# A change to a kernel

A Trainium2 kernel in raw Bass. Each change is traced through the code before it is run; then its result is given, and at the end why.

## The inputs

The reference program's inputs, by name, type and shape:

~~~text
x: float32 [3125, 128]
src: int32 [100000]
dst: int32 [100000]
edge_type_8: int32 [100000]
L0_gnn_weight: float32 [4, 128, 128]
L0_gnn_w_ih: float32 [384, 128]
L0_gnn_w_hh: float32 [384, 128]
L0_gnn_b_ih: float32 [384]
L0_gnn_b_hh: float32 [384]
L1_gnn_W0: float32 [128, 128]
L1_gnn_b0: float32 [128]
L1_gnn_W1: float32 [128, 128]
L1_gnn_b1: float32 [128]
L2_gnn_weight: float32 [8, 128, 128]
L2_gnn_self_weight: float32 [128, 128]
L3_gnn_W_in: float32 [128, 256]
L3_gnn_b_in: float32 [256]
L3_gnn_router_W: float32 [3, 512, 8]
L3_gnn_router_b: float32 [3, 8]
L3_gnn_weak_W: float32 [3, 4, 256, 256]
L3_gnn_weak_b: float32 [3, 4, 256]
L3_gnn_strong_W1: float32 [3, 4, 256, 512]
L3_gnn_strong_b1: float32 [3, 4, 512]
L3_gnn_strong_W2: float32 [3, 4, 512, 256]
L3_gnn_strong_b2: float32 [3, 4, 256]
L3_gnn_conf_W: float32 [3, 256, 1]
L3_gnn_conf_b: float32 [3, 1]
L3_gnn_W_out: float32 [256, 128]
L3_gnn_b_out: float32 [128]
~~~

## The kernel

This version passes the check below. Parts that the changes do not touch are left out, as marked.

~~~python
from contextlib import ExitStack
import numpy as np
import concourse.bass as bass
from concourse import mybir
dt = mybir.dt
F32, F16, BF16, F8 = dt.float32, dt.float16, dt.bfloat16, dt.float8e4
I32, U16, U8 = dt.int32, dt.uint16, dt.uint8
ALU = mybir.AluOpType
ACT = mybir.ActivationFunctionType
# ... lines 10 to 19 stand in the diff
def build_program(nc, x, src, dst, et, g_w, g_ih, g_hh, g_bih, g_bhh, c_w0, c_b0, c_w1, c_b1,
                  r_w, r_self, m_win, m_bin, m_rw, m_rb, m_ww, m_wb, m_w1, m_b1, m_w2, m_b2,
                  m_cw, m_cb, m_wout, m_bout, out):
    N, D = x.shape
    E = src.shape[0]
    NT = -(-N // P)
    NP = NT * P
    TAIL = N - (NT - 1) * P
    NW = -(-N // WN)
    NG = -(-NW // GW)
    NWP = NG * GW
    NC = NWP * WN
    U = SLOTS * GW
# ... lines 33 to 39 stand in the diff
    EC = E // EP
# ... lines 41 to 47 left out
    done = {k: top.enter_context(nc.semaphore(f"done_{k}")) for k in ("pe", "dve", "act", "pool")}
    count = {k: 0 for k in done}
    def tick(k, inst):
        count[k] += 1
        inst.then_inc(done[k], 1)
        return done[k], count[k]
    seen = {k: {} for k in engines}
    def need(k, *tokens):
        for t in tokens:
            if t is None:
                continue
            if isinstance(t, list):
                need(k, *t)
                continue
            sem, value = t
            if seen[k].get(sem.name, 0) < value:
                engines[k].wait_ge(sem, value)
                seen[k][sem.name] = value
    slots = {}
    def dma(k, name, out_, in_, **kw):
        if name not in slots:
            slots[name] = [top.enter_context(nc.semaphore(f"dma_{name}")), 0]
        s = slots[name]
        engines[k].dma_start(out_, in_, **kw).then_inc(s[0], 16)
        s[1] += 16
        return s[0], s[1]
    def gather(name, out_, table, idx):
# ... lines 75 to 77 left out
        nc.gpsimd.indirect_dma_start(out=out_, out_offset=None, in_=table,
                                     in_offset=bass.IndirectOffsetOnAxis(ap=idx, axis=0)).then_inc(s[0], 16)
        s[1] += 16
        return s[0], s[1]
    def V(inst):
        return tick("dve", inst)
    def S(inst):
        return tick("act", inst)
    def G(inst):
        return tick("pool", inst)
    def T(inst):
        return tick("pe", inst)
    def scope():
        return ExitStack()
    made = []
    def sbuf(ctx, name, shape, dtype):
        made.append(name)
        return ctx.enter_context(nc.sbuf_tensor(f"{name}_{len(made)}", shape, dtype))
    def barrier():
        nc.all_engine_barrier()
    vec, act, pool, pe, sp = nc.vector, nc.scalar, nc.gpsimd, nc.tensor, nc.sync
# ... lines 99 to 101 left out
    pd = nc.dram_tensor("packed_counts", (NP, NP), I32).ap()
    sd = nc.dram_tensor("packed_sym", (NP, NP), I32).ap()
    deg_row = nc.dram_tensor("deg_row", (N,), F32).ap()
# ... lines 105 to 112 left out
    xpark = nc.dram_tensor("x_parked", (P, NT * D), F32).ap()
    bank = [top.enter_context(nc.psum_tensor(f"bank{i}", [P, BANK], F32)) for i in range(8)]
    A = sbuf(top, "counts", [P, NT, NC], F8)
    ident = sbuf(top, "ident", [P, P], F32)
    ones_bf = sbuf(top, "ones_bf", [P, 1], BF16)
# ... lines 118 to 120 left out
    xn = sbuf(top, "x_nodes", [P, NT, D], F32)
    t_ones = V(vec.memset(ones_f[:], 1.0))
    t_onesb = V(vec.memset(ones_bf[:], 1.0))
# ... lines 124 to 129 left out
    t_x = [dma("sp", "x_tail", xn[0:TAIL, NT - 1, :], x[full:N, :])]
    for i0 in range(0, NT - 1, 4):
        t_x.append(dma("sp", f"x_{i0}", xn[:, i0:i0 + 4, :],
                       x[i0 * P:(i0 + 4) * P, :].rearrange("(i p) f -> p i f", p=P)))
    with scope() as c1:
        thr = sbuf(c1, "thr", [P, WB], F32)
        row = sbuf(c1, "row", [P, WB], I32)
        with scope() as c0:
# ... lines 138 to 164 left out
            t_lb = dma("sp", "last_in", lastb[:], bass.AP(last_dram.tensor, 0, [[0, P], [1, NLG]]))
# ... lines 166 to 175 left out
            barrier()
# ... lines 177 to 179 left out
        with scope() as c0:
# ... lines 181 to 186 left out
            def v(inst):
                need("dve", V(inst))
# ... lines 189 to 213 left out
            free = [None] * 8
# ... lines 215 to 232 left out
            barrier()
        HC = 2 * WCOL
        cols = sbuf(c1, "cols", [P, HC, U], BF16)
# ... lines 236 to 250 stand in the diff
        strip_free = [None, None]
        strip_tok = []
        packed_out = []
        for g in range(NG):
            q = g % 2
            sc = [scal[:, i, g].rearrange("p j w -> p (j w)")[:, None, :] for i in range(3)]
# ... lines 257 to 260 left out
            t_oh = V(vec.tensor_tensor(oh_w[q][:], oh_s[q][:], sc[2].to_broadcast([P, P, U]), ALU.mult))
            need("pe", t_oh)
# ... lines 263 to 269 stand in the diff
            for w in range(GW):
                ab = AB[w // 4]
# ... lines 272 to 278 stand in the diff
                ho = bank[hk][:, (w % 2) * HC:(w % 2 + 1) * HC]
                for j in range(SLOTS):
# ... lines 281 to 285 left out
                    t_h = pe.matmul(ho, oh_w[q][:, :, u], oh_c[q][:, :, u], start=(j == 0), stop=(j == SLOTS - 1))
# ... lines 287 to 295 left out
                if w % 4 == 3:
                    need("act", t_pa)
# ... lines 298 to 330 stand in the diff
        return ap[0:full, :].rearrange("(i p) f -> p i f", p=P), ap[full:N, :]
    bank_free = [None] * 8
    scale_tmp = {}
    fast = True
    def feature_pair(ctx, name, width=D):
# ... lines 336 to 341 stand in the diff
    def now(k):
        return done[k], count[k]
    def v(inst):
        t_ = V(inst)
        need("dve", t_)
        return t_
# ... lines 348 to 352 left out
        return P if i < NT - 1 else TAIL
# ... lines 354 to 390 stand in the diff
            need("act", T(tt))
# ... lines 392 to 398 stand in the diff
        c, cw = ch
        need("pe", bank_free[bk])
        for i in range(NT):
# ... lines 402 to 408 stand in the diff
                              start=(i == 0 and part == 0), stop=(i == NT - 1 and part == 1))
        return T(m)
# ... lines 411 to 419 left out
    def add_to_x(bk, ch, tok):
        r_, i0, n_ = chunk_rows(ch)
        need("dve", tok)
        o = xn[0:r_, i0:i0 + n_, :]
        bank_free[bk] = V(vec.tensor_tensor(o, o, bank[bk][0:r_, 0:n_ * P].rearrange("p (i f) -> p i f", f=D), ALU.add))
        return bank_free[bk]
    def split_from_bank(bk, h16, ch, tok, scale):
        r_, i0, n_ = chunk_rows(ch)
# ... lines 428 to 432 left out
        hi, lo = (h16[0:r_, part, i0:i0 + n_, :] for part in range(2))
# ... lines 434 to 436 left out
        bank_free[bk] = V(vec.scalar_tensor_tensor(lo, s3, scale, hi, ALU.mult, ALU.subtract))
# ... lines 438 to 444 left out
    def weight_maxima(ctx):
        NLAY, PIECE = m_w1.shape[0], 2048
        part = wide_scales["part"]
        stage = sbuf(ctx, "w_stage", [P, PIECE], F32)
        t0 = v(vec.memset(part[:], 0.0))
# ... lines 450 to 462 left out
    def make_lists(ctx):
# ... lines 464 to 478 left out
        barrier()
    loop_sems = []
    def scatter_sum(nm, target, passes):
        if not loop_sems:
            loop_sems.extend(top.enter_context(nc.semaphore("loop_" + k)) for k in ("dve", "pe", "feat", "sum", "put"))
        s_dve, s_pe, s_feat, s_sum, s_put = loop_sems
        with scope() as c:
# ... lines 486 to 516 left out
            for from_, to_ in passes:
                barrier()
# ... lines 519 to 521 left out
                barrier()
                with nc.Fori(0, ET) as t_:
# ... lines 524 to 528 left out
                    vec.tensor_copy(wide_[:], sf[:, 0:1].to_broadcast([P, P])).then_inc(s_dve, 1)
                    pool.wait_ge(s_dve, 2)
                    pool.indirect_dma_start(out=msg[:], out_offset=None, in_=feat,
                                            in_offset=bass.IndirectOffsetOnAxis(ap=gi[:], axis=0)).then_inc(s_feat, 16)
                    pool.indirect_dma_start(out=cur[:], out_offset=None, in_=target,
                                            in_offset=bass.IndirectOffsetOnAxis(ap=si[:], axis=0)).then_inc(s_sum, 16)
# ... lines 535 to 537 left out
                    vec.tensor_scalar(eq[:], bank[0][:, 0:P], sf[:, 0:1], None, ALU.is_equal).then_inc(s_dve, 1)
                    vec.wait_ge(s_dve, 5)
                    vec.tensor_tensor(before[:], eq[:], low[:], ALU.mult).then_inc(s_dve, 1)
                    vec.wait_ge(s_dve, 6)
                    vec.tensor_reduce(rep[:], before[:], axis=AX.X, op=ALU.max).then_inc(s_dve, 1)
                    vec.wait_ge(s_dve, 7)
                    vec.scalar_tensor_tensor(before[:, 0:1], spare[:], sf[:, 0:1], rep[:], ALU.subtract, ALU.mult).then_inc(s_dve, 1)
                    vec.wait_ge(s_dve, 8)
                    vec.tensor_tensor(wi[:], before[:, 0:1], sf[:], ALU.add).then_inc(s_dve, 1)
# ... lines 547 to 551 left out
                    vec.tensor_tensor(new[:], bank[1][:, 0:P], cur[:], ALU.add).then_inc(s_dve, 1)
                    pool.wait_ge(s_dve, 10)
                    pool.indirect_dma_start(out=target, out_offset=bass.IndirectOffsetOnAxis(ap=wi[:], axis=0),
                                            in_=new[:], in_offset=None).then_inc(s_put, 16)
# ... lines 556 to 558 left out
                    barrier()
# ... lines 560 to 562 left out
                    barrier()
            barrier()
    chunk_buf = {}
    def load_sums(bk, table, r0, ch, at_col=0):
        buf_ = chunk_buf["buf"]
        need("sp", chunk_buf.get("free"))
        R_, i0, n_ = chunk_rows(ch)
# ... lines 570 to 578 left out
        chunk_buf["free"] = T(m)
        return chunk_buf["free"]
# ... lines 581 to 597 stand in the diff
            need("sp", t)
            t = dma("sp", "deg_in", nd[:, 0, :], deg_row.rearrange("(p c) -> p c", p=EP))
# ... lines 600 to 608 left out
            barrier()
    def symmetric_steps(ctx):
        cuts = [(0, 7), (7, 6), (13, 6), (19, 6)]
        pieces = [(j, i0, n_) for j in range(NT) for i0, n_ in cuts]
        R = 3
        rs = [sbuf(ctx, f"sym_rows{r}", [P, 7 * P], I32) for r in range(R)]
        cs = [sbuf(ctx, f"sym_cols{r}", [P, 7, P], I32) for r in range(R)]
        pdv = pd.rearrange("(i p) n -> p i n", p=P)
        sdv = sd.rearrange("(i p) n -> p i n", p=P)
        rows_free, cols_free, loaded = [None] * R, [None] * R, {}
        def load(n):
            if n >= len(pieces):
                return
            j, i0, n_ = pieces[n]
            r = n % R
            need("sp", rows_free[r])
            t_r = dma("sp", f"sym_r{r}", rs[r][:, 0:n_ * P], pd[j * P:(j + 1) * P, i0 * P:(i0 + n_) * P])
            need("sp", cols_free[r])
            loaded[n] = t_r, dma("sp", f"sym_c{r}", cs[r][:, 0:n_, :], pdv[:, i0:i0 + n_, j * P:(j + 1) * P])
        load(0)
        load(1)
        for n, (j, i0, n_) in enumerate(pieces):
            r = n % R
            load(n + 2)
            yield
            t_r, t_c = loaded.pop(n)
            need("pe", t_r)
            need("dve", t_c)
            for g0 in range(0, n_, 4):
                k = 6 + (g0 // 4) % 2
                g = min(4, n_ - g0)
                need("pe", bank_free[k])
                for i in range(g):
                    m = pe.transpose(bank[k][:, i * P:(i + 1) * P], rs[r][:, (g0 + i) * P:(g0 + i + 1) * P].bitcast(F32), ident[:])
                t_t = rows_free[r] = T(m)
                need("dve", t_t)
                o = cs[r][:, g0:g0 + g, :].rearrange("p i n -> p (i n)").bitcast(U16)
                bank_free[k] = V(vec.tensor_tensor(o, o, bank[k][:, 0:g * P].bitcast(U16), ALU.add))
                if g0 + 4 < n_:
                    yield
            need("sp", bank_free[k], bank_free[6 + (k + 1) % 2])
# ... lines 650 to 661 stand in the diff
            wl = sbuf(c, "g_wl", [P, NL, D], F32)
# ... lines 663 to 665 left out
            t_wl = dma("act", "g_wl", wl[:], g_w.rearrange("l i o -> i l o"))
# ... lines 667 to 669 left out
            for n_, a in (("ih", g_ih), ("hh", g_hh)):
# ... lines 671 to 675 left out
                    m = pe.transpose(bank[7][:, b * P:(b + 1) * P], raw[:, b, :], ident[:])
# ... lines 677 to 702 stand in the diff
                bank_free[BM] = t_m = S(act.activation(m_, bank[BM][:, 0:cw], ACT.Copy))
                need("pe", bank_free[BR], bank_free[BZ], bank_free[BI], bank_free[BH])
# ... lines 705 to 710 stand in the diff
                t_i = T(pe.matmul(bank[BI][:, 0:cw], wt["ih"][:, 2, :], m_, start=True, stop=True))
                last_use[("pe", q)] = t_i
                need("act", t_r, last_use.get(("dve", q)))
                bank_free[BR] = t0 = S(act.activation(r_, bank[BR][:, 0:cw], ACT.Sigmoid, bias=bb[:, 2, 0:1]))
                need("act", t_z)
                bank_free[BZ] = t_zz = S(act.activation(z_, bank[BZ][:, 0:cw], ACT.Sigmoid, bias=bb[:, 2, 1:2]))
                need("dve", t0, t_hh)
                bank_free[BH] = v(vec.scalar_tensor_tensor(t_, bank[BH][:, 0:cw], bb[:, 1, 2:3], r_, ALU.add, ALU.mult))
                need("dve", t_i)
                bank_free[BI] = t0 = v(vec.tensor_tensor(t_, t_, bank[BI][:, 0:cw], ALU.add))
                need("act", t0)
                t0 = S(act.activation(n_, t_, ACT.Tanh, bias=bb[:, 0, 2:3]))
                need("dve", t0)
                v(vec.tensor_tensor(t_, h_, n_, ALU.subtract))
# ... lines 725 to 731 stand in the diff
                t0 = node_tiles_to_bank(BT, ht[:, c_:c_ + cw], CH[ci])
                if l == NL - 1:
                    add_to_x(BT, CH[ci], t0)
# ... lines 735 to 741 stand in the diff
                new = {}
# ... lines 743 to 756 stand in the diff
                        tiles_of(CH[LC - 1])[0][0]: last_two[0], tiles_of(CH[LC])[0][0]: last_two[1]})}
                else:
# ... lines 759 to 771 stand in the diff
            w01 = [sbuf(c, f"c_w{i}", [P, D], F32) for i in range(2)]
            b01 = sbuf(c, "c_b", [P, 2], F32)
            mx = sbuf(c, "c_mx", [P, len(CH)], F32)
            sc = sbuf(c, "c_sc", [P, 4], F32)
            buf = {n_: [sbuf(c, f"c_{n_}{i}", [P, BANK], F32) for i in range(2)] for n_ in ("ag", "t", "o")}
            ld = [dma("sp", "c_w0", w01[0][:], c_w0), dma("sp", "c_w1", w01[1][:], c_w1),
# ... lines 778 to 798 stand in the diff
                bank_free[2 + q] = t0 = S(act.activation(t_, bank[2 + q][:, 0:cw], ACT.Identity, bias=b01[:, 0:1]))
                need("dve", t0)
                use[("t", q)] = v(vec.tensor_tensor(y_, t_, dinv[:, c_:c_ + cw], ALU.mult))
# ... lines 802 to 807 stand in the diff
                q = ci % 2
# ... lines 809 to 816 left out
            sum_all(h16)
# ... lines 818 to 828 stand in the diff
                use[("ag", q)] = t0 = T(pe.matmul(bank[2 + q][:, 0:cw], w01[1][:], ag, start=True, stop=True))
# ... lines 830 to 834 left out
            barrier()
    def block_relations():
        PT = 5
        RW = BANK // 2
        WRING, RING = 4, 3
        ACT_PIECES = (3 * PT,)
# ... lines 841 to 847 stand in the diff
            ws = sbuf(c, "r_ws", [P, D], F32)
# ... lines 849 to 851 left out
            accb = sbuf(c, "r_accb", [P, 2, 4 * RW], BF16)
# ... lines 853 to 862 stand in the diff
            sdv = sd.rearrange("(i p) n -> p i n", p=P)
# ... lines 864 to 866 left out
            def finish_unit(ch, h, t_mm, t_acc, pair, q):
                c_, cw = ch
                ts = tiles_of(ch)
                if fast:
# ... lines 871 to 888 left out
                    r_, _, n_ = chunk_rows(ch)
# ... lines 890 to 942 left out
            def fetch(n):
                if n < len(pieces):
                    u, p0 = pieces[n]
                    c_, cw = units[u][0]
                    q = n % WRING
                    need("sp", *use.get(("wd", q), ()))
                    ready[("wd", n)] = dma("sp", f"r_wd{q}", wd[q][:, :, 0:cw], sdv[:, p0:p0 + PT, c_:c_ + cw])
            def spread(n):
                if n >= len(pieces):
                    return
                u, p0 = pieces[n]
                (c_, cw), h = units[u]
                q, r, qa = n % WRING, n % RING, u % 2
                if p0 == 0:
                    need("pool", use.get(("acc", qa)))
                    need("pool", G(pool.memset(acc[qa][:], 0)))
                need("dve", ready.pop(("wd", n)))
# ... lines 960 to 966 stand in the diff
                    need("dve", use.get(("f8", r)))
                    t1_ = V(vec.tensor_copy(f8[r][:, :, 0:4 * cw], bytes_, saturate=False))
                need("pool", t0)
                for i in range(PT):
                    g_ = 0 if p0 + i < 13 else 1
                    t_acc[u] = G(pool.tensor_tensor(acc[qa][:, g_, 0:cw], acc[qa][:, g_, 0:cw], wd[q][:, i, 0:cw], ALU.add))
                    need("pool", t_acc[u])
                use[("wd", q)] = [t_acc[u], t1_]
                ready[("f8", n)] = t1_
            if not fast:
# ... lines 977 to 993 stand in the diff
                            m = pe.matmul(bank[pair[b]][:, 0:2 * cw], h16[:, part, p0 + i, :], f_[:, 2 * b:2 * b + 2, :],
# ... lines 995 to 1009 left out
            barrier()
    def block_experts():
        NLAY, H = m_rw.shape[0], m_win.shape[1]
        KB = H // P
        NWK, NSG = m_ww.shape[1], m_w1.shape[1]
        NE = NWK + NSG
        FB = m_w1.shape[3] // P
        with scope() as c:
            h2 = sbuf(c, "m_h", [P, NT, H], F32)
            bcast = sbuf(c, "m_bias", [P, NE * H], F32)
            agg = sbuf(c, "m_agg", [P, KB, BANK], F32)
# ... lines 1021 to 1024 left out
            sc = sbuf(c, "m_sc", [P, 4], F32)
# ... lines 1026 to 1045 left out
            power_scale(wmax[:], wsc[:], winv[:], wwork[:])
# ... lines 1047 to 1053 stand in the diff
                bin_ = sbuf(c0, "m_bin", [P, H], F32)
# ... lines 1055 to 1067 stand in the diff
                    bank_free[6 + q] = t0 = S(act.activation(xT[q][:, 0:n_ * P], bank[6 + q][:, 0:n_ * P], ACT.Copy))
# ... lines 1069 to 1076 left out
                barrier()
            with scope() as c0:
                h16 = feature_pair(c0, "m_h16", H)
                SL = 2 * BANK
# ... lines 1081 to 1088 stand in the diff
                spare = xroom[:, (NSH - 2) * BANK:NSH * BANK]
# ... lines 1090 to 1095 left out
                assert len(order) == NPC
# ... lines 1097 to 1105 stand in the diff
                    ld_r = [dma("act", "m_rw", rw[:, :, 0:NE], m_rw[l].rearrange("(k p) e -> p k e", p=P)),
# ... lines 1107 to 1111 left out
                    for k, (n_, e) in enumerate(order):
# ... lines 1113 to 1117 left out
                        else:
                            w_, nb = (m_w1, KB) if n_ == "w1" else (m_w2, FB)
# ... lines 1120 to 1143 left out
                    t0 = T(pe.matmul(bank[7][:, 0:1], ones_f[0:1, :], sc[0:1, 1:2], start=True, stop=True))
# ... lines 1145 to 1150 stand in the diff
                    v(vec.tensor_scalar(ks[:, 0:1], sc[:, 0:1], float(H), wmax[:, l:l + 1], ALU.mult, ALU.mult))
# ... lines 1152 to 1158 left out
                    t_h = []
                    if not fast:
                        t_h = [v(vec.tensor_scalar(h16, h2[:], sc[:, 1:2], None, ALU.mult))]
# ... lines 1162 to 1169 left out
                    t_agg = {}
                    def edges(ci):
                        c_, cw = CH[ci]
# ... lines 1173 to 1184 left out
                    def turn(ci):
                        c_, cw = CH[ci]
# ... lines 1187 to 1197 left out
                    def mean(ci):
                        c_, cw = CH[ci]
                        need("dve", use["t_invd"], use.get("agg"), use.get("agg16"))
# ... lines 1201 to 1207 stand in the diff
                        use["t_agg16"] = v(vec.scalar_tensor_tensor(agg16[:, 1, :, 0:cw], agg[:, :, 0:cw], sc[:, 1:2],
                                                                    agg16[:, 0, :, 0:cw], ALU.mult, ALU.subtract))
                    def route(ci):
# ... lines 1211 to 1219 left out
                        R_, _, n_ = chunk_rows(CH[ci])
# ... lines 1221 to 1229 left out
                        def wide(a):
                            return a[:, :, None].to_broadcast([R_, n_, NE])
# ... lines 1232 to 1366 left out
                    barrier()
                barrier()
            with scope() as c0:
# ... lines 1370 to 1376 left out
                for ci in range(len(CH)):
# ... lines 1378 to 1399 left out
                    i0, n_ = ts[0][0], len(ts)
# ... lines 1401 to 1405 left out
                barrier()
    def network():
        with scope() as c:
            if not fast:
                with scope() as c0:
# ... lines 1411 to 1418 stand in the diff
    room = A[:].rearrange("p i c -> p (i c)").bitcast(F32)
# ... lines 1420 to 1426 left out
    with nc.Else():
        count.update(at_branch)
        for n_, s in slots.items():
# ... lines 1430 to 1434 left out
        fast = False
# ... lines 1436 to 1455 left out
~~~

## The check

Each version is built for the chip and then run in the instruction-level simulator with its race detector on. The run must end, and the outputs must be finite and agree with the reference within bounds. A version can fail by a data race, a semaphore race, a deadlock, NaN or inf, wrong values, a read of memory that it has not written, or a refusal by the build. The simulator fills memory that was never written with NaN and refuses most reads of bytes that still belong to an earlier tile. The race detector takes semaphore waits and drains, with what follows from them, as order. Queue order serves between TensorE's matmuls and transposes, except in the row-tile case below; on another engine it does not order a compute instruction's write after an earlier compute instruction's read, whatever the distance. It also counts as data races, when nothing orders them, two engines on one PSUM bank and 32-partition quadrant, reads included; two matmuls from different row tiles of one tiling mode into one bank and quadrant; and two Pool instructions in which different Q7 cores both read or both write the same 16 partitions, the cores being counted from each operand's start partition. A wait on an engine's compute instruction covers its earlier compute instructions. Most reads of SBUF or PSUM bytes last written under another tensor's name are refused, padding included.

## Change 1, to the kernel above

~~~diff
--- before.py
+++ after.py
@@ -10,10 +10,11 @@
 AX = mybir.AxisListType
 P = 128
 BANK = 512
-WN = 4
+WN = 5
 SLOTS = 2
 ALIGN = 32
 GW = 8
+COUNT_SCALE = 0.25
 COUNT_MAX = 7
 EPS = 1e-5
 FIXED = 4096.0
@@ -33,7 +34,10 @@
     WB = -(-NWP // P)
     WCOL = WN * NT
     SLOTN = SLOTS * P
-    STRIP = P // WN // GW
+    STRIP = 4
+    SW = STRIP * GW * WN
+    NSTR = -(-NG // STRIP)
+    assert NSTR * SW == NP and 4 * WCOL <= BANK
     NREL = r_w.shape[0]
     CH = [(c, min(BANK, N - c)) for c in range(0, N, BANK)]
     EP = 125
@@ -236,15 +240,26 @@
         oh_s = [sbuf(c1, f"oh_s{i}", [P, P, U], BF16) for i in range(2)]
         oh_w = [sbuf(c1, f"oh_w{i}", [P, P, U], BF16) for i in range(2)]
         oh_c = [sbuf(c1, f"oh_c{i}", [P, HC, U], BF16) for i in range(2)]
-        strip = [sbuf(c1, f"strip{i}", [P, NT, P], I32) for i in range(2)]
-        sqsum = sbuf(c1, "sqsum", [P, NT, GW * WN], F32)
-        sq = sbuf(c1, "sq", [P, NT, GW * WN], F32)
-        t_am = G(pool.memset(sqsum[:], 0.0))
+        strip = [sbuf(c1, f"strip{i}", [P, NT, SW], I32) for i in range(2)]
+        codes, found = (sbuf(c1, n_, [P, NT, SW // 4], I32) for n_ in ("codes", "found"))
+        need("dve", V(vec.memset(codes[:], 0)))
+        degs = sbuf(c1, "degs", [1, NP], F32)
         t_cols = G(pool.iota(cols[:], pattern=[[1, HC], [0, U]], base=0, channel_multiplier=0,
                              allow_small_or_imprecise_dtypes=True))
         need("dve", t_cols)
-        need("pool", t_am)
-        AB, HB = (0, 1), (2, 3, 4, 5, 6, 7)
+        evacuated = {}
+        def with_strip(j, tok):
+            c_ = j * SW
+            w_ = min(SW, NC - c_)
+            need("pe", tok, free[DB])
+            for i in range(NT):
+                m = pe.matmul(bank[DB][0:1, 0:w_], ones_bf[:], A[:, i, c_:c_ + w_], start=(i == 0), stop=(i == NT - 1))
+            need("act", T(m))
+            free[DB] = S(act.activation(degs[:, c_:c_ + w_], bank[DB][0:1, 0:w_], ACT.Copy, scale=1.0 / COUNT_SCALE))
+            need("dve", tok)
+            o = codes[:, :, 0:w_ // 4]
+            v(vec.tensor_tensor(o, o, A[:, :, c_:c_ + w_].bitcast(I32), ALU.bitwise_or))
+        AB, HB, DB = (0, 1), (2, 3, 4, 5, 6), 7
         free = [None] * 8
         hb = 0
         used = [None, None]
@@ -263,7 +278,7 @@
             st = (g // STRIP) % 2
             if g % STRIP == 0:
                 need("act", strip_free[st])
-                if (g // STRIP) == NT - 1:
+                if (g // STRIP) == NSTR - 1:
                     need("dve", strip_free[st])
                     need("act", V(vec.memset(strip[st][:], 0)))
             a_toks = []
@@ -272,7 +287,7 @@
                 if w % 4 == 0:
                     need("pe", free[ab])
                 if w % 2 == 0:
-                    hk = HB[hb % 6]
+                    hk = HB[hb % 5]
                     hb += 1
                     need("pe", free[hk])
                 ao = bank[ab][:, (w % 4) * WCOL:(w % 4 + 1) * WCOL]
@@ -298,33 +313,37 @@
                     d0 = g * GW * WN + (w - 3) * WN
                     free[ab] = S(act.activation(
                         A[:, :, d0:d0 + 4 * WN].rearrange("p s x -> p x s"),
-                        bank[ab][:, 0:4 * WCOL].rearrange("p (x s) -> p x s", s=NT), ACT.Copy, saturate=False))
+                        bank[ab][:, 0:4 * WCOL].rearrange("p (x s) -> p x s", s=NT), ACT.Copy, scale=COUNT_SCALE,
+                        saturate=False))
             used[q] = (done["pe"], count["pe"])
             t_a_evac = (done["act"], count["act"])
             need("pool", t_a_evac)
-            ag = A[:, :, g * GW * WN:(g + 1) * GW * WN]
-            need("pool", G(pool.tensor_tensor(sq[:], ag, ag, ALU.mult)))
-            t_am = G(pool.tensor_tensor(sqsum[:], sqsum[:], sq[:], ALU.add))
-            need("pool", t_am)
+            if g % STRIP == 1 and g > STRIP:
+                with_strip(g // STRIP - 1, evacuated[g - 2])
+            evacuated[g] = t_a_evac
             if g % STRIP == STRIP - 1 or g == NG - 1:
                 j = g // STRIP
                 need("sp", t_a_evac)
-                strip_free[st] = dma("sp", f"strip{st}", pd.rearrange("(i p) n -> p i n", p=P)[:, :, j * P:(j + 1) * P],
+                strip_free[st] = dma("sp", f"strip{st}", pd.rearrange("(i p) n -> p i n", p=P)[:, :, j * SW:(j + 1) * SW],
                                      strip[st][:])
                 packed_out = [strip_free[0], strip_free[1]]
         chk = sbuf(c1, "chk", [P, 2], F32)
         chr_ = sbuf(c1, "chr", [1, 4], F32)
-        need("dve", t_am)
-        v(vec.tensor_reduce(chk[:, 0:1], sqsum[:], axis=AX.XY, op=ALU.max))
-        need("pe", (done["dve"], count["dve"]))
+        with_strip(NSTR - 1, evacuated[NG - 1])
+        need("sp", free[DB])
+        t_deg = dma("sp", "deg_out", deg_row.rearrange("(a n) -> a n", a=1), degs[:, 0:N])
+        v(vec.tensor_scalar(codes[:], codes[:], 6, 0x01010101, ALU.logical_shift_right, ALU.bitwise_and))
+        v(vec.tensor_copy(found[:].bitcast(F32), codes[:]))
+        v(vec.tensor_reduce(chk[:, 0:1], found[:].bitcast(F32), axis=AX.XY, op=ALU.max))
+        need("pe", (done["dve"], count["dve"]), free[DB], free[6])
         pe.matmul(bank[7][0:1, 0:1], hits[:], ones_f[:, 0:1], start=True, stop=True)
         t = T(pe.transpose(bank[6][0:1, 0:P], chk[:, 0:1], ident[:]))
         need("dve", t)
         v(vec.tensor_reduce(chr_[:, 0:1], bank[6][0:1, 0:P], axis=AX.X, op=ALU.max))
-        v(vec.tensor_scalar(chr_[:, 1:2], chr_[:, 0:1], float((COUNT_MAX + 1) ** 2), None, ALU.is_lt))
+        v(vec.tensor_scalar(chr_[:, 1:2], chr_[:, 0:1], 0.0, None, ALU.is_equal))
         v(vec.tensor_scalar(chr_[:, 2:3], bank[7][0:1, 0:1], float(E), None, ALU.is_equal))
         v(vec.tensor_tensor(flag[:], chr_[:, 1:2], chr_[:, 2:3], ALU.mult))
-        need("sp", *packed_out)
+        need("sp", t_deg, *packed_out)
         barrier()
     def node_rows(ap):
         full = (NT - 1) * P
@@ -336,6 +355,8 @@
         if fast:
             return sbuf(ctx, name, [P, 2, NT, width], F16)
         return sbuf(ctx, name, [P, NT, width], F32)[:]
+    def count_scale():
+        return COUNT_SCALE if fast else 1.0
     def sum_all(nm):
         if not fast:
             scatter_sum(nm, sums, [("src", "to_dst")])
@@ -354,37 +375,64 @@
     def tiles_of(ch):
         c, cw = ch
         return [(c // P + k, k) for k in range(-(-cw // P))]
-    def layer_norm(hn):
-        with scope() as c:
-            sq_ = sbuf(c, "ln_sq", [P, NT, D], F32)
-            st_ = sbuf(c, "ln_st", [P, 3, NT], F32)
-            need("dve", *t_x)
-            v(vec.tensor_reduce(st_[:, 0, :], xn[:], axis=AX.X, op=ALU.add))
-            v(vec.tensor_scalar(st_[:, 0, :], st_[:, 0, :], 1.0 / D, None, ALU.mult))
-            v(vec.tensor_tensor(hn[:], xn[:], st_[:, 0, :, None].to_broadcast([P, NT, D]), ALU.subtract))
-            need("act", now("dve"))
-            need("dve", S(act.activation(sq_[:], hn[:], ACT.Square)))
-            v(vec.tensor_reduce(st_[:, 1, :], sq_[:], axis=AX.X, op=ALU.add))
-            v(vec.tensor_scalar(st_[:, 1, :], st_[:, 1, :], 1.0 / D, EPS, ALU.mult, ALU.add))
-            need("act", now("dve"))
-            need("dve", S(act.activation(st_[:, 2, :], st_[:, 1, :], ACT.Sqrt)))
-            v(vec.reciprocal(st_[:, 2, :], st_[:, 2, :]))
-            v(vec.tensor_tensor(hn[:], hn[:], st_[:, 2, :, None].to_broadcast([P, NT, D]), ALU.mult))
-            v(vec.tensor_scalar(hn[:], hn[:], 0.0, None, ALU.max))
-            barrier()
-    def split_fixed(h16, hn):
-        if not fast:
-            return [v(vec.tensor_scalar(h16, hn[:], FIXED, None, ALU.mult))]
-        need("act", now("dve"))
-        need("dve", S(act.activation(h16[:, 0], hn[:], ACT.Copy, scale=FIXED)))
-        return [v(vec.scalar_tensor_tensor(h16[:, 1], hn[:], FIXED, h16[:, 0], ALU.mult, ALU.subtract))]
-    def to_feature_rows(ht, hn, width=N):
+    LT = 4
+    def layer_norm(ctx, hn, h16=None, residual=False, among=()):
+        groups = [slice(i, min(i + LT, NT)) for i in range(0, NT, LT)]
+        sq_ = [sbuf(ctx, f"ln_sq{i}", [P, LT, D], F32) for i in range(2)]
+        st_ = sbuf(ctx, "ln_st", [P, 3, NT], F32)
+        need("dve", *t_x)
+        tok, t_hn, t_h = {}, {}, {}
+        def wide(g, r):
+            return st_[:, r, groups[g], None].to_broadcast([P, groups[g].stop - groups[g].start, D])
+        def square(g):
+            return sq_[g % 2][:, 0:groups[g].stop - groups[g].start, :]
+        def center(g):
+            s = groups[g]
+            v(vec.tensor_reduce(st_[:, 0, s], xn[:, s, :], axis=AX.X, op=ALU.add))
+            v(vec.tensor_scalar(st_[:, 0, s], st_[:, 0, s], 1.0 / D, None, ALU.mult))
+            need("act", v(vec.tensor_tensor(hn[:, s, :], xn[:, s, :], wide(g, 0), ALU.subtract)), tok.get(("sum", g - 2)))
+            tok[("sq", g)] = S(act.activation(square(g), hn[:, s, :], ACT.Square))
+        def variance(g):
+            s = groups[g]
+            need("dve", tok[("sq", g)])
+            tok[("sum", g)] = v(vec.tensor_reduce(st_[:, 1, s], square(g), axis=AX.X, op=ALU.add))
+            need("act", v(vec.tensor_scalar(st_[:, 1, s], st_[:, 1, s], 1.0 / D, EPS, ALU.mult, ALU.add)))
+            tok[("sd", g)] = S(act.activation(st_[:, 2, s], st_[:, 1, s], ACT.Sqrt))
+        def scale(g):
+            s = groups[g]
+            need("dve", tok[("sd", g)])
+            v(vec.reciprocal(st_[:, 2, s], st_[:, 2, s]))
+            t_hn[g] = v(vec.scalar_tensor_tensor(hn[:, s, :], hn[:, s, :], 0.0, wide(g, 2), ALU.max, ALU.mult))
+            if h16 is not None and fast:
+                need("act", t_hn[g])
+                tok[("hi", g)] = S(act.activation(h16[:, 0, s, :], hn[:, s, :], ACT.Copy, scale=FIXED))
+        def low(g):
+            s = groups[g]
+            if h16 is not None:
+                if fast:
+                    need("dve", tok[("hi", g)])
+                    t0 = v(vec.scalar_tensor_tensor(h16[:, 1, s, :], hn[:, s, :], FIXED, h16[:, 0, s, :], ALU.mult, ALU.subtract))
+                    t0 = [tok[("hi", g)], t0]
+                else:
+                    t0 = [v(vec.tensor_scalar(h16[:, s, :], hn[:, s, :], FIXED, None, ALU.mult))]
+                t_h.update({i: t0 for i in range(s.start, s.stop)})
+            if residual:
+                v(vec.tensor_tensor(xn[:, s, :], xn[:, s, :], hn[:, s, :], ALU.add))
+        stages = [center, variance, scale, low]
+        for x_ in range(len(groups) + len(stages) - 1):
+            if x_ in among:
+                among[x_]()
+            for y_, stage in enumerate(stages):
+                if 0 <= x_ - y_ < len(groups):
+                    stage(x_ - y_)
+        return t_hn, t_h
+    def to_feature_rows(ht, hn, t_hn):
         toks = []
-        for i0 in range(0, NT, 4):
-            k = 6 + (i0 // 4) % 2
-            need("pe", bank_free[k], now("dve"))
+        for i0 in range(0, NT, LT):
+            k = 6 + (i0 // LT) % 2
+            need("pe", bank_free[k], t_hn[i0 // LT])
             w_ = 0
-            for i in range(i0, min(i0 + 4, NT)):
+            for i in range(i0, min(i0 + LT, NT)):
                 r_ = rows_of(i)
                 tt = pe.transpose(bank[k][:, w_:w_ + r_], hn[0:r_, i, :], ident[0:r_, 0:r_])
                 w_ += r_
@@ -392,7 +440,7 @@
             bank_free[k] = S(act.activation(ht[:, i0 * P:i0 * P + w_], bank[k][:, 0:w_], ACT.Copy))
             toks.append(bank_free[k])
         return toks[-1]
-    def sum_edges(bk, h16, ch, tok, before=None, aside=None):
+    def sum_edges(bk, h16, ch, tok, before=None, aside=None, gate=None):
         if not fast:
             need("pe", *tok.values())
             return load_sums(bk, sums, 0, ch)
@@ -402,7 +450,9 @@
             if before and i in before:
                 before[i]()
             need("pe", tok[i])
-            if aside is not None and i % 2 == 1 and cw == BANK:
+            if gate is not None and i in (3, 7, 11, 15, 19):
+                step(gate)
+            if aside is not None and i % 3 == 2:
                 step(aside)
             for part in range(2):
                 m = pe.matmul(bank[bk][:, 0:cw], h16[:, part, i, :], A[:, i, c:c + cw],
@@ -581,17 +631,8 @@
     def degrees():
         with scope() as c1:
             nd = sbuf(c1, "nd", [EP, 3, N // EP], F32)
-            if fast:
-                degs = sbuf(c1, "degs", [1, N], F32)
-                for ci, (c, cw) in enumerate(CH):
-                    need("pe", bank_free[ci % 8])
-                    for i in range(NT):
-                        m = pe.matmul(bank[ci % 8][0:1, 0:cw], ones_bf[:], A[:, i, c:c + cw], start=(i == 0), stop=(i == NT - 1))
-                    need("dve", T(m))
-                    t = bank_free[ci % 8] = V(vec.tensor_copy(degs[:, c:c + cw], bank[ci % 8][0:1, 0:cw]))
-                need("sp", t)
-                t = dma("sp", "deg_out", deg_row.rearrange("(a n) -> a n", a=1), degs[:])
-            else:
+            t = None
+            if not fast:
                 scatter_sum(None, sums, [("src", "to_dst")])
                 t = dma("sp", "deg_out", deg_row.rearrange("(p c) -> p c", p=EP),
                         bass.AP(sums.tensor, 0, [[N // EP * D, EP], [D, N // EP]]), allow_slow_non_contiguous=True)
@@ -650,12 +691,12 @@
             cols_free[r] = dma("sp", f"sym_o{r}", sdv[:, i0:i0 + n_, j * P:(j + 1) * P], cs[r][:, 0:n_, :])
         scale_tmp["sym"] = [t for t in cols_free]
         yield
+    aside = {}
     def step(bg):
         next(bg, None)
     def block_gru():
         with scope() as c:
             hn = sbuf(c, "g_hn", [P, NT, D], F32)
-            layer_norm(hn)
             NL = g_w.shape[0]
             h16 = [feature_pair(c, f"g_h16{i}") for i in range(2)]
             ht = sbuf(c, "g_ht", [P, N], F32)
@@ -677,26 +718,22 @@
                 t_tr = T(m)
                 need("act", t_tr)
                 bank_free[7] = t_w = S(act.activation(wt[n_][:], bank[7][:, 0:3 * P].rearrange("p (b o) -> p b o", b=3), ACT.Copy))
+            t_hn, tok = layer_norm(c, hn, h16[0], residual=True)
             need("dve", *t_b)
             t_bb = v(vec.tensor_tensor(bb[:, 2, :], bb[:, 0, :], bb[:, 1, :], ALU.add))
-            v(vec.tensor_tensor(xn[:], xn[:], hn[:], ALU.add))
             v(vec.memset(h16[1][:, :, NT - 1, :] if fast else h16[1][:, NT - 1, :], 0.0))
-            t_h = split_fixed(h16[0], hn)
-            t_ht = to_feature_rows(ht, hn)
-            need("pe", t_wl, t_w, t_ht)
-            need("act", t_bb)
-            need("dve", t_ht)
             buf = {n_: [sbuf(c, f"g_{n_}{i}", [P, BANK], F32) for i in range(2)] for n_ in ("ag", "m", "r", "z", "t", "n")}
-            bg = symmetric_steps(c) if fast else iter(())
+            bg = aside["steps"]
             BR, BZ, BI, BH, BM, BT = 2, 3, 4, 5, 6, 7
             last_use = {}
-            def gate(ci, l, t_agg):
+            def gate(ci, l, t_agg, new):
                 c_, cw = CH[ci]
                 q = ci % 2
                 ag, m_, r_, z_, t_, n_ = (buf[b][q][:, 0:cw] for b in ("ag", "m", "r", "z", "t", "n"))
                 h_ = ht[:, c_:c_ + cw]
                 need("act", t_agg, last_use.get(("pe", q)))
-                bank_free[q] = t0 = S(act.activation(ag, bank[q][:, 0:cw], ACT.Copy, scale=1.0 / FIXED))
+                bank_free[q] = t0 = S(act.activation(ag, bank[q][:, 0:cw], ACT.Copy, scale=1.0 / FIXED / count_scale()))
+                yield
                 need("pe", t0, bank_free[BM])
                 t0 = T(pe.matmul(bank[BM][:, 0:cw], wl[:, l, :], ag, start=True, stop=True))
                 need("act", t0)
@@ -705,6 +742,7 @@
                 pe.matmul(bank[BR][:, 0:cw], wt["hh"][:, 0, :], h_, start=True, stop=False)
                 pe.matmul(bank[BZ][:, 0:cw], wt["hh"][:, 1, :], h_, start=True, stop=False)
                 t_hh = T(pe.matmul(bank[BH][:, 0:cw], wt["hh"][:, 2, :], h_, start=True, stop=True))
+                yield
                 need("pe", t_m)
                 t_r = T(pe.matmul(bank[BR][:, 0:cw], wt["ih"][:, 0, :], m_, start=False, stop=True))
                 t_z = T(pe.matmul(bank[BZ][:, 0:cw], wt["ih"][:, 1, :], m_, start=False, stop=True))
@@ -725,7 +763,7 @@
                 need("dve", t_zz)
                 v(vec.tensor_tensor(t_, t_, z_, ALU.mult))
                 last_use[("dve", q)] = t0 = v(vec.tensor_tensor(h_, t_, n_, ALU.add))
-                return t0
+                new[ci] = t0
             def finish(ci, l, t_new, toks):
                 need("pe", t_new)
                 c_, cw = CH[ci]
@@ -735,7 +773,6 @@
                 else:
                     t0 = split_from_bank(BT, h16[(l + 1) % 2], CH[ci], t0, FIXED)
                     toks.update({i: t0 for i, _ in tiles_of(CH[ci])})
-            tok = {i: t_h for i in range(NT)}
             LC = len(CH) - 1
             for l in range(NL):
                 toks = {}
@@ -743,14 +780,20 @@
                 cur, nxt = h16[l % 2], h16[(l + 1) % 2]
                 if l == 0 or not fast:
                     sum_all(cur)
-                    t_agg = {0: sum_edges(0, cur, CH[0], tok, aside=bg)}
+                    t_agg = {0: sum_edges(0, cur, CH[0], tok)}
+                if l == 0:
+                    t_ht = to_feature_rows(ht, hn, t_hn)
+                    need("pe", t_wl, t_w, t_ht)
+                    need("act", t_bb)
+                    need("dve", t_ht)
                 for ci in range(len(CH)):
+                    cell = gate(ci, l, t_agg[ci], new)
                     if ci < LC:
-                        t_agg[ci + 1] = sum_edges((ci + 1) % 2, cur, CH[ci + 1], tok, aside=bg)
-                    new[ci] = gate(ci, l, t_agg[ci])
+                        t_agg[ci + 1] = sum_edges((ci + 1) % 2, cur, CH[ci + 1], tok, aside=bg, gate=cell)
+                    for _ in cell:
+                        pass
                     if 0 < ci < LC:
                         finish(ci - 1, l, new[ci - 1], toks)
-                    step(bg)
                 last_two = [lambda c=c: finish(c, l, new[c], toks) for c in (LC - 1, LC)]
                 if fast and l < NL - 1:
                     t_agg = {0: sum_edges(0, nxt, CH[0], toks, aside=bg, before={
@@ -759,13 +802,10 @@
                     last_two[0]()
                     last_two[1]()
                 tok = toks
-            for _ in bg:
-                pass
             barrier()
     def block_gcn():
         with scope() as c:
             hn = sbuf(c, "c_hn", [P, NT, D], F32)
-            layer_norm(hn)
             h16 = feature_pair(c, "c_h16")
             yt = sbuf(c, "c_yt", [P, N], F32)
             dinv = sbuf(c, "c_dinv", [P, N], F32)
@@ -778,21 +818,20 @@
                   dma("act", "c_b0", b01[:, 0:1], c_b0.rearrange("(p a) -> p a", a=1)),
                   dma("act", "c_b1", b01[:, 1:2], c_b1.rearrange("(p a) -> p a", a=1)),
                   dma("sp", "c_dinv", dinv[:], bass.AP(dinv_row.tensor, 0, [[0, P], [1, N]]))]
-            t_h = split_fixed(h16, hn)
+            _, tok = layer_norm(c, hn, h16)
             for k in ("pe", "act", "dve"):
                 need(k, *ld)
             use = {}
             sum_all(h16)
-            tok = {i: t_h for i in range(NT)}
             t_agg = {0: sum_edges(0, h16, CH[0], tok)}
             for ci, (c_, cw) in enumerate(CH):
                 if ci + 1 < len(CH):
-                    t_agg[ci + 1] = sum_edges((ci + 1) % 2, h16, CH[ci + 1], tok)
+                    t_agg[ci + 1] = sum_edges((ci + 1) % 2, h16, CH[ci + 1], tok, aside=aside["steps"])
                 q = ci % 2
                 ag, t_ = buf["ag"][q][:, 0:cw], buf["t"][q][:, 0:cw]
                 y_ = yt[:, c_:c_ + cw]
                 need("act", t_agg[ci], use.get(("ag", q)), use.get(("t", q)))
-                bank_free[q] = t0 = S(act.activation(ag, bank[q][:, 0:cw], ACT.Copy, scale=1.0 / FIXED))
+                bank_free[q] = t0 = S(act.activation(ag, bank[q][:, 0:cw], ACT.Copy, scale=1.0 / FIXED / count_scale()))
                 need("pe", t0, bank_free[2 + q])
                 use[("ag", q)] = t0 = T(pe.matmul(bank[2 + q][:, 0:cw], w01[0][:], ag, start=True, stop=True))
                 need("act", t0)
@@ -802,6 +841,7 @@
                 v(vec.tensor_reduce(mx[:, ci:ci + 1], y_, axis=AX.X, op=ALU.max, apply_absolute_value=True))
             v(vec.tensor_reduce(sc[:, 0:1], mx[:], axis=AX.X, op=ALU.max))
             power_scale(sc[:, 0:1], sc[:, 1:2], sc[:, 2:3], sc[:, 3:4])
+            v(vec.tensor_scalar(sc[:, 3:4], sc[:, 2:3], 1.0 / count_scale(), None, ALU.mult))
             t_h = [(done["pe"], count["pe"])]
             toks = {}
             for ci, (c_, cw) in enumerate(CH):
@@ -818,11 +858,11 @@
             t_agg = {0: sum_edges(0, h16, CH[0], toks)}
             for ci, (c_, cw) in enumerate(CH):
                 if ci + 1 < len(CH):
-                    t_agg[ci + 1] = sum_edges((ci + 1) % 2, h16, CH[ci + 1], toks)
+                    t_agg[ci + 1] = sum_edges((ci + 1) % 2, h16, CH[ci + 1], toks, aside=aside["steps"])
                 q = ci % 2
                 ag, o_ = buf["ag"][q][:, 0:cw], buf["o"][q][:, 0:cw]
                 need("dve", t_agg[ci], use.get(("ag", q)))
-                bank_free[q] = v(vec.scalar_tensor_tensor(ag, bank[q][:, 0:cw], sc[:, 2:3], yt[:, c_:c_ + cw],
+                bank_free[q] = v(vec.scalar_tensor_tensor(ag, bank[q][:, 0:cw], sc[:, 3:4], yt[:, c_:c_ + cw],
                                                           ALU.mult, ALU.add))
                 t0 = v(vec.tensor_tensor(ag, ag, dinv[:, c_:c_ + cw], ALU.mult))
                 need("pe", t0, bank_free[2 + q])
@@ -841,7 +881,6 @@
         CR = [(c, min(RW, N - c)) for c in range(0, N, RW)]
         with scope() as c:
             hn = sbuf(c, "r_hn", [P, NT, D], F32)
-            layer_norm(hn)
             h16 = feature_pair(c, "r_h16")
             ht = sbuf(c, "r_ht", [P, N], F32)
             wr = sbuf(c, "r_w", [P, NREL, D], F32)
@@ -853,10 +892,10 @@
             dg = sbuf(c, "r_dg", [P, 2, 4], F32)
             ags = sbuf(c, "r_ags", [P, 4, RW], F32)
             ld = [dma("sp", "r_wr", wr[:], r_w.rearrange("r i o -> i r o")), dma("sp", "r_ws", ws[:], r_self)]
-            t_h = split_fixed(h16, hn)
-            t_ht = to_feature_rows(ht, hn)
-            need("pe", t_h, t_ht, t_onesb, now("dve"), *ld)
+            need("pe", t_onesb, *ld)
             if not fast:
+                t_hn, t_h = layer_norm(c, hn, h16)
+                need("pe", to_feature_rows(ht, hn, t_hn))
                 both = [("src", "to_type_dst"), ("dst", "to_type_src")]
                 scatter_sum(None, degs8, both)
                 scatter_sum(h16, sums, both)
@@ -960,7 +999,7 @@
                 t0 = v(vec.tensor_scalar(wd[q][:, :, 0:cw], wd[q][:, :, 0:cw], 4 * h, 0x0F0F0F0F,
                                          ALU.logical_shift_right, ALU.bitwise_and))
                 bytes_ = wd[q][:, :, 0:cw].bitcast(U8)
-                if p0 in ACT_PIECES:
+                if p0 in ACT_PIECES or n < 2:
                     need("act", t0, use.get(("f8", r)))
                     t1_ = S(act.activation(f8[r][:, :, 0:4 * cw], bytes_, ACT.Copy, saturate=False))
                 else:
@@ -977,17 +1016,20 @@
                 for ch, h in units:
                     for _ in finish_unit(ch, h, None, None, (0, 1), 0):
                         pass
-            for n in range(3):
-                fetch(n)
-            spread(0)
-            spread(1)
+            else:
+                for n in range(3):
+                    fetch(n)
+                t_hn, t_h = layer_norm(c, hn, h16, among={3: lambda: spread(0), 4: lambda: spread(1)})
             for n, (u, p0) in enumerate(pieces):
                 (c_, cw), h = units[u]
                 pair = (0, 1) if u % 2 == 0 else (2, 3)
                 r = n % RING
                 fetch(n + 3)
                 need("pe", bank_free[pair[0]], bank_free[pair[1]], ready.pop(("f8", n)))
+                if n == 2:
+                    need("pe", to_feature_rows(ht, hn, t_hn))
                 for i in range(PT):
+                    need("pe", t_h[p0 + i])
                     f_ = f8[r][:, i, 0:4 * cw].rearrange("p (n k) -> p k n", k=4)
                     for part in range(2):
                         for b in range(2):
@@ -1047,7 +1089,7 @@
             bank_free[6] = bank_free[7] = now("dve")
             with scope() as c0:
                 hn = sbuf(c0, "m_hn", [P, NT, D], F32)
-                layer_norm(hn)
+                t_hn, _ = layer_norm(c0, hn)
                 need("sp", now("dve"))
                 t_park = dma("sp", "park", xpark, xn[:].rearrange("p i f -> p (i f)"))
                 win = sbuf(c0, "m_win", [P, H], F32)
@@ -1055,13 +1097,13 @@
                 xT = [sbuf(c0, f"m_xT{i}", [P, BANK], F32) for i in range(2)]
                 ld = [dma("act", "m_win", win[:], m_win),
                       dma("act", "m_bin", bin_[:], bass.AP(m_bin.tensor, m_bin.offset, [[0, P], [1, H]]))]
-                need("pe", now("dve"), *ld)
+                need("pe", *ld)
                 need("dve", *ld)
                 xt_free = [None, None]
-                for i0 in range(0, NT, 4):
-                    q = (i0 // 4) % 2
-                    n_ = min(4, NT - i0)
-                    need("pe", bank_free[6 + q])
+                for i0 in range(0, NT, LT):
+                    q = (i0 // LT) % 2
+                    n_ = min(LT, NT - i0)
+                    need("pe", bank_free[6 + q], t_hn[i0 // LT])
                     for k in range(n_):
                         m = pe.transpose(bank[6 + q][:, k * P:(k + 1) * P], hn[:, i0 + k, :], ident[:])
                     need("act", T(m), xt_free[q])
@@ -1081,8 +1123,6 @@
                 NPC = 2 * NSG + NWK // 2
                 wroom = sbuf(c0, "m_weights", [P, NPC, SL], F32)
                 b1 = sbuf(c0, "m_b1", [P, NSG * FB], F32)
-                b1s = sbuf(c0, "m_b1s", [P, NSG * FB], F32)
-                ks = sbuf(c0, "m_ks", [P, 8], F32)
                 NSH = 6
                 xroom = xn[:].rearrange("p i f -> p (i f)")
                 sh = [xroom[:, i * BANK:(i + 1) * BANK].bitcast(F16) for i in range(NSH)]
@@ -1097,9 +1137,11 @@
                 wtmp = sbuf(c0, "m_wtmp", [P, 2 * H], F32)
                 tmp = [wtmp[:, i * H:(i + 1) * H] for i in range(2)]
                 invd = sbuf(c0, "m_invd", [P, BANK], F32)
-                lg = sbuf(c0, "m_lg", [P, 4, NE + 1], F32)
-                rt = [sbuf(c0, f"m_rt{i}", [P, 4, NE], F32) for i in range(5)]
-                sm = sbuf(c0, "m_sm", [P, 10, 4], F32)
+                rt = [sbuf(c0, f"m_rt{i}", [P, 4, NE], F32) for i in range(4)]
+                small = xroom[:, NSH * BANK:]
+                lg = small[:, 0:4 * (NE + 1)].rearrange("p (t e) -> p t e", e=NE + 1)
+                sm = small[:, 36:76].rearrange("p (s t) -> p s t", t=4)
+                b1s, ks = small[:, 76:76 + NSG * FB], small[:, 92:100]
                 gates = [sbuf(c0, f"m_g{i}", [P, 4, NE], F32) for i in range(2)]
                 v(vec.memset(rw[:, KB:2 * KB, NE:NE + 1], 0.0))
                 for l in range(NLAY):
@@ -1145,6 +1187,7 @@
                     need("dve", t0)
                     v(vec.tensor_copy(sc[:, 0:1], bank[7][:, 0:1]))
                     power_scale(sc[:, 0:1], sc[:, 1:2], sc[:, 2:3], sc[:, 3:4])
+                    v(vec.tensor_scalar(sc[:, 3:4], sc[:, 2:3], 1.0 / count_scale(), None, ALU.mult))
                     bank_free[6] = bank_free[7] = now("dve")
                     need("act", now("dve"))
                     need("dve", ld_b1)
@@ -1201,7 +1244,7 @@
                         for kb in range(KB):
                             need("dve", t_agg[(ci, kb)])
                             bank_free[kb] = use["invd"] = v(vec.scalar_tensor_tensor(
-                                agg[:, kb, 0:cw], bank[kb][:, 0:cw], sc[:, 2:3], invd[:, 0:cw], ALU.mult, ALU.mult))
+                                agg[:, kb, 0:cw], bank[kb][:, 0:cw], sc[:, 3:4], invd[:, 0:cw], ALU.mult, ALU.mult))
                         need("act", now("dve"), use.get("agg16"))
                         t0 = S(act.activation(agg16[:, 0, :, 0:cw], agg[:, :, 0:cw], ACT.Copy, scale=sc[:, 1:2]))
                         need("dve", t0)
@@ -1411,8 +1454,14 @@
                     make_lists(c0)
                 chunk_buf["buf"] = room[:, 0:4 * D].rearrange("p (i f) -> p i f", f=D)
             degrees()
-            block_gru()
-            block_gcn()
+            with scope() as c0:
+                aside["steps"] = symmetric_steps(c0) if fast else iter(())
+                step(aside["steps"])
+                block_gru()
+                block_gcn()
+                for _ in aside["steps"]:
+                    pass
+                barrier()
             wide_scales["part"] = sbuf(c, "w_part", [P, 4, m_w1.shape[0], 2], F32)
             block_relations()
             block_experts()
~~~

### Trace

1. Hunks in order.
- Constants: `WN` 5, `COUNT_SCALE` 0.25, `STRIP` 4, `SW`, `NSTR`.
- Count phase: wider `strip`, new `codes`/`found`/`degs`, `with_strip` on bank 7, H banks 2-6, scaled write of `A`, bit test instead of squares, `deg_out` moved here.
- `layer_norm` in groups of four tiles, no inner scope, no barrier. `to_feature_rows` waits per group.
- `sum_edges` gains `gate` and steps `aside` at `i % 3 == 2`. `degrees` loses its fast branch.
- GRU: `gate` becomes a generator. GCN: steps the symmetric work and rescales by `sc[:, 3:4]`.
- Relations: `layer_norm(..., among=...)`, two more ACT pieces. Experts: small buffers move into `xroom`, `rt` 5 to 4.
- Network: `symmetric_steps(c0)` lives in a scope around GRU and GCN.

2. Shapes. The cuts give NT = 25, and N // 125 being whole gives N = 3125, NP = 3200, TAIL = 53. Then NW = 625, NG = 79, NC = 3160, WCOL = 125, SW = 160, NSTR = 20. The assertion holds: 20*160 = 3200 and 500 <= 512. A pair of H outputs takes 2*250 = 500 columns, inside a bank.

3. Does `with_strip` see finished columns? At g = 5 it takes strip 0 with `evacuated[3]`; at g = 77, strip 18 with `evacuated[75]`; after the loop, strip 19 with `evacuated[78]`, `w_` = 120. Columns 0..3159 of `degs` are written and 0..3124 read, and `need("sp", free[DB])` precedes the DMA. Bank 7 is guarded by `free[DB]`, and the final `hits` matmul waits on it too. Every offset and the 3160-byte row divide by 4, so the I32 view is aligned.

4. Is the count test right? In fp8e4 with bias 7, 7*0.25 = 1.75 is 0x3E and 8*0.25 = 2.0 is 0x40. Bit 6 is therefore set exactly from 8 up. ORing, shifting by 6 and masking with 0x01010101 leaves zero when all counts are at most 7. Raw bits survive bitwise operations on VectorE, as the Trainium skill's page "DVE: scalar operands, raw-bit mode, write accounting and state across instructions" states. Degrees come back with scale 4, exactly.

5. Space in the count phase: A 79000, xn 12800, cols 8000, oh_s and oh_w 16384, oh_c 16000, strips 32000, codes and found 8000, degs 12800 make 184984 bytes. `scal` and constants are partly hidden, and about 28000 bytes remain below about 212,800. No overflow is shown.

6. `layer_norm`, 7 groups. `square(g)` is reused after `("sum", g - 2)`, waited on by ACT. `scale` writes `hn` after DVE has waited for the Square. `low` waits for ACT's high half. Moving max before the positive factor keeps the value. `t_h` maps all 25 tiles to both tokens.

7. GRU generator. At ci = 0 the cell yields between chunks of `sum_edges(1, ...)`. Its first part frees bank 0, while the sum accumulates in bank 1. The BR/BZ groups stay open across a yield, but `aside` touches only banks 6 and 7, each through `bank_free`. The cell is exhausted before `new[ci]` is used. At ci = 6 no sum is issued and the `for _ in cell` loop drives it. No cycle appears.

8. Scaling elsewhere: GRU and first GCN sum divide by `count_scale()`; the second GCN sum and experts use `sc[:, 3:4]`. Relations read packed counts through `sdv`, not `A`, so no factor is missing.

9. Experts' views: xn holds 3200 floats, leaving 128 after `NSH*BANK` = 3072. lg takes up to 36, sm 36..75, b1s from 76, ks 92..99; disjoint for NE = 8 and NSG*FB <= 16. Whether hidden lines use `rt[4]` is not shown.

10. Life of the `sym_cols` buffers. They are now allocated in `c0` first, right after network's own tensors: rows at relative bytes 0..10751, cols0 10752..14335, cols1 to 17919, cols2 to 21503. There are 4*25 = 100 pieces. Each ends with `cols_free[r] = dma("sp", f"sym_o{r}", ...)`, which reads `cs[r]`. `load` waits on `cols_free[r]` only to reuse a slot, so outputs 97, 98 and 99 get no wait there. After draining, the code does `barrier()` and closes `c0`.

11. Does that barrier cover the DMAs? A barrier orders engines. A DMA's data is done only when its semaphore has its full count, as "DMA: Bandwidth & Descriptors" in the Trainium skill says. The count phase itself does `need("sp", t_deg, *packed_out)` before its barrier. The new `c0` has no such wait; the tokens are only stored in `scale_tmp["sym"]`.

12. What lands there next? The small `w_part`, then `r_hn` (12800 bytes), then `r_h16` from relative 12896. Piece 99 has r = 0 and n_ = 6, so its DMA reads cols0 bytes 10752..13823. Group 0's high half, written by ACT in `scale(0)` at x_ = 2, covers 12896..13919. They overlap. Before the change, the sym buffers stood behind hn, two h16 pairs, ht and the weights, well above these bytes.

13. Is ACT ordered after the DMA some other way? In the relations block, its printed waits up to that write are DVE tokens of the norm. `spread(0)` makes DVE wait on a `wd` load, which could carry an SP wait on the sym outputs, but only from x_ = 3; group 0's ACT write is already issued at x_ = 2. `*ld` is waited on by PE only. The old barrier inside `layer_norm` is gone. Lines around the `sdv` view are left out and might hold a wait on more engines.

14. Weighing. Counting, scaling, generators and banks hold up. The unguarded place is the reuse of `sym_cols` by the relations block while the last `sym_o` DMAs have no printed wait. It does not depend on timing, since the detector goes by order. The expected first failure is a data race between the `sym_o` DMA read and the write of `r_h16` (or `r_hn`), with the hidden lines as the main doubt.

Verdict before the run: it fails with a data race (chance of passing: 42 in 100).

### Result

The version passed the check.

## Why change 1 passed

A near version failed with a data race:

~~~text
PsumBankConflict: PSUM bank conflict (core 0): PE WRITE(bank7) and the earlier Activation READ(bank7) both use PSUM bank 7, partitions 0-31, and nothing orders them: the earlier instruction is Activation instruction #512 and engine PE is only synchronized with Activation instructions through #511.
Prior Instruction I-6253 : ACT Activation wait:S[done_pe]>=524 out=[dt.float32@degs_42_set+3040:[[3200, 1], [1, 120]]] in=[dt.float32@bank7_set:[[512, 1], [1, 120]], 0, 4, 0] func=ActivationFunctionType.Copy  update:S[done_act]++1
[cut]
~~~

From that version to this one:

~~~diff
--- before.py
+++ after.py
@@ -336,5 +336,5 @@
         v(vec.tensor_copy(found[:].bitcast(F32), codes[:]))
         v(vec.tensor_reduce(chk[:, 0:1], found[:].bitcast(F32), axis=AX.XY, op=ALU.max))
-        need("pe", (done["dve"], count["dve"]))
+        need("pe", (done["dve"], count["dve"]), free[DB], free[6])
         pe.matmul(bank[7][0:1, 0:1], hits[:], ones_f[:, 0:1], start=True, stop=True)
         t = T(pe.transpose(bank[6][0:1, 0:P], chk[:, 0:1], ident[:]))
~~~

The easiest place to break is bank 7 after the last strip. `with_strip(NSTR - 1, evacuated[NG - 1])` puts column sums there, and ACT reads them with `w_` = 120. The `hits` matmul then writes `bank[7][0:1, 0:1]`.

The old wait, `(done["dve"], count["dve"])`, does not cover that read. In `with_strip`, DVE waits only for `tok`, the group's earlier ACT evacuation, and never for the copy into `degs`. The near version's message shows this: the read is Activation #512, with output `degs_42_set+3040` and 120 columns, while PE is synchronized only through #511, likely that evacuation.

This version adds `free[DB]`, the token of that very copy, so PE waits for #512 before writing bank 7. `free[6]` is the token of the last ACT read of bank 6, which the H outputs use, as they did before the change; it adds no wait, since PE has already waited for `evacuated[NG - 1]` in `with_strip`, which covers that read.

The message states the conflict rule, and the Trainium skill's "PSUM — Partial Sum Buffer" agrees: two engines may not use one bank and quadrant together. The pass shows that the checker accepts the order; it settles nothing about the chip.

In the other places the printed lines hold: 7*0.25 stays below the tested bit and 8*0.25 sets it, and the rescaling reaches each sum over `A`.

The trace in hindsight. Steps 11 to 14 went wrong; what step 10 says of the waits in `load` agrees with the printed code. They turned `cols_free[r] = dma("sp", f"sym_o{r}", ...)` followed by `barrier()` into an expected race. The passing run reports no such race.

Three premises were joined without proof: that the barrier leaves these DMAs unordered, that `r_h16` lands on the old `sym_cols` bytes, and that no later wait reaches ACT. Step 11 took `need("sp", t_deg, *packed_out)` as evidence about the barrier, though it shows only what one site does. It also said that the tokens are "only stored" in `scale_tmp["sym"]`; the printed line keeps them where a line left out may read them, so it cannot show that no later consumer exists.

The printed code defines `barrier()` as `nc.all_engine_barrier()` and shows neither its treatment of DMAs nor the allocator's placement. That should have kept the suspicion open rather than make it the verdict. Which premise is false is not settled by this run.

Step 3 reached the right guard, `free[DB]`, but in half a sentence, without showing that the DVE token misses the `degs` copy. It did not mention `free[6]`.

To carry over. When a PSUM bank gains a new reader on another engine, check that the next writer waits for that reader's own token or for something that covers it, such as a later compute token of the same engine or a barrier, since a wait on a third engine carries, of that reader's engine, only what the third engine had itself waited for.
